# A change to a kernel

A Trainium2 kernel in Tile for eight cores. Each change is traced through the code before it is run; then its result is given, and at the end why.

## The reference

~~~python
import numpy as np
import jax
import jax.numpy as jnp
def _softmax(x, axis=-1):
    return jax.nn.softmax(x, axis=axis)
def _gelu(x):
    return jax.nn.gelu(x, approximate=True)
def _silu(x):
    return jax.nn.silu(x)
def _sigmoid(x):
    return jax.nn.sigmoid(x)
def _layernorm(x, axis=-1, eps=1e-05):
    m = jnp.mean(x, axis=axis, keepdims=True)
    v = jnp.var(x, axis=axis, keepdims=True)
    return (x - m) / jnp.sqrt(v + eps)
def _scatter_add(tgt, idx, src, axis=0):
    return tgt.at[idx].add(src)
def _segment_sum(src, seg, n):
    return jax.ops.segment_sum(src, seg, n)
kernel_name = 'mk_adaln_d1_jaxref_r4_faec64'
def setup_float32(seed: int=0):
    np.random.seed(seed)
    _w = jnp.asarray
    def _L0_attn_setup():
        import jax, jax.numpy as jnp
        import numpy as np
        Q_H, KV_H, DIM = (32, 8, 1024)
        HEAD_DIM = DIM // Q_H
        FACTOR = Q_H // KV_H
        BS, SL = (2, 512)
        key = jax.random.key(0)
        ks = jax.random.split(key, 9)
        s_in = 1.0 / np.sqrt(DIM)
        x = jax.random.normal(ks[0], (BS, SL, DIM), dtype=jnp.float32)
        wq_w = jax.random.uniform(ks[1], (DIM, Q_H * HEAD_DIM), jnp.float32, -s_in, s_in)
        wq_b = jax.random.uniform(ks[2], (Q_H * HEAD_DIM,), jnp.float32, -s_in, s_in)
        wk_w = jax.random.uniform(ks[3], (DIM, KV_H * HEAD_DIM), jnp.float32, -s_in, s_in)
        wk_b = jax.random.uniform(ks[4], (KV_H * HEAD_DIM,), jnp.float32, -s_in, s_in)
        wv_w = jax.random.uniform(ks[5], (DIM, KV_H * HEAD_DIM), jnp.float32, -s_in, s_in)
        wv_b = jax.random.uniform(ks[6], (KV_H * HEAD_DIM,), jnp.float32, -s_in, s_in)
        wo_w = jax.random.uniform(ks[7], (DIM, DIM), jnp.float32, -s_in, s_in)
        wo_b = jax.random.uniform(ks[8], (DIM,), jnp.float32, -s_in, s_in)
        return {'x': x, 'wq_w': wq_w, 'wq_b': wq_b, 'wk_w': wk_w, 'wk_b': wk_b, 'wv_w': wv_w, 'wv_b': wv_b, 'wo_w': wo_w, 'wo_b': wo_b}
    _L0_attn_in = _L0_attn_setup()
    def _L0_ffn_setup():
        import jax, jax.numpy as jnp
        import numpy as np
        LORA_SCALE = 16.0 / jnp.sqrt(16.0)
        TOP_K = 2
        key = jax.random.key(0)
        k1, k2, k3, k4 = jax.random.split(key, 4)
        B_, S, D, O, E, R = (4, 512, 1024, 1024, 4, 16)
        x = jax.random.normal(k1, (B_, S, D), dtype=jnp.float32)
        router_w = jax.random.normal(k2, (E, D), dtype=jnp.float32) * 0.02
        A = jax.random.normal(k3, (E, R, D), dtype=jnp.float32) * 0.02
        B = jax.random.normal(k4, (O,), dtype=jnp.float32)
        B = jax.random.normal(k4, (E, O, R), dtype=jnp.float32) * 0.02
        return {'x': x, 'router_w': router_w, 'A': A, 'B': B}
    _L0_ffn_in = _L0_ffn_setup()
    _L0_c = _w((lambda *s: np.random.randn(*s).astype(np.float32) * 0.05)(4, 1024))
    _L0_wmod = _w((lambda *s: np.random.randn(*s).astype(np.float32) * 0.05)(1024, 6 * 1024) * 1024 ** (-0.5))
    _d = {'L0_attn_x': _L0_attn_in['x'], 'L0_attn_wq_w': _L0_attn_in['wq_w'], 'L0_attn_wq_b': _L0_attn_in['wq_b'], 'L0_attn_wk_w': _L0_attn_in['wk_w'], 'L0_attn_wk_b': _L0_attn_in['wk_b'], 'L0_attn_wv_w': _L0_attn_in['wv_w'], 'L0_attn_wv_b': _L0_attn_in['wv_b'], 'L0_attn_wo_w': _L0_attn_in['wo_w'], 'L0_attn_wo_b': _L0_attn_in['wo_b'], 'L0_ffn_router_w': _L0_ffn_in['router_w'], 'L0_ffn_A': _L0_ffn_in['A'], 'L0_ffn_B': _L0_ffn_in['B'], 'L0_c': _L0_c, 'L0_wmod': _L0_wmod}
    _x0 = _d['L0_attn_x']
    _d['L0_attn_x'] = jax.random.normal(jax.random.fold_in(jax.random.key(0), 1), (4, 1024, 1024), dtype=_x0.dtype)
    del _x0
    return _d
def reference_float32(L0_attn_x, L0_attn_wq_w, L0_attn_wq_b, L0_attn_wk_w, L0_attn_wk_b, L0_attn_wv_w, L0_attn_wv_b, L0_attn_wo_w, L0_attn_wo_b, L0_ffn_router_w, L0_ffn_A, L0_ffn_B, L0_c, L0_wmod):
    def _L0_attn_ref(x, wq_w, wq_b, wk_w, wk_b, wv_w, wv_b, wo_w, wo_b):
        import jax, jax.numpy as jnp
        import numpy as np
        Q_H, KV_H, DIM = (32, 8, 1024)
        HEAD_DIM = DIM // Q_H
        FACTOR = Q_H // KV_H
        BS, SL = (2, 512)
        bs, sl, _ = x.shape
        q = (x @ wq_w + wq_b).reshape(bs, sl, Q_H, HEAD_DIM)
        k = (x @ wk_w + wk_b).reshape(bs, sl, KV_H, HEAD_DIM)
        v = (x @ wv_w + wv_b).reshape(bs, sl, KV_H, HEAD_DIM)
        qg = q.reshape(bs, sl, KV_H, FACTOR, HEAD_DIM)
        scale = 1.0 / jnp.sqrt(jnp.asarray(HEAD_DIM, x.dtype))
        attn = jnp.einsum('bqhfd,bkhd->bhfqk', qg, k) * scale
        att = jax.nn.softmax(attn, axis=-1)
        a = jnp.einsum('bhfqk,bkhd->bqhfd', att, v)
        a = a.reshape(bs, sl, DIM)
        return a @ wo_w + wo_b
    def _L0_ffn_ref(x, router_w, A, B):
        import jax, jax.numpy as jnp
        import numpy as np
        LORA_SCALE = 16.0 / jnp.sqrt(16.0)
        TOP_K = 2
        D = x.shape[-1]
        flat = x.reshape(-1, D)
        logits = flat @ router_w.T
        topk_vals, topk_idx = jax.lax.top_k(logits, TOP_K)
        sparse = jnp.full_like(logits, -jnp.inf)
        rows = jnp.arange(logits.shape[0])[:, None]
        sparse = sparse.at[rows, topk_idx].set(topk_vals)
        gates = jax.nn.softmax(sparse, axis=-1)
        mid = jnp.einsum('tf,erf->ter', flat, A)
        all_deltas = jnp.einsum('ter,eor->teo', mid, B) * LORA_SCALE
        delta = jnp.einsum('te,teo->to', gates, all_deltas)
        return delta.reshape(*x.shape[:-1], -1)
    x = L0_attn_x
    mod = (_silu(L0_c) @ L0_wmod).reshape(L0_c.shape[0], 6, 1, -1)
    sa, ca, ga, sb, cb, gb = (mod[:, 0], mod[:, 1], mod[:, 2], mod[:, 3], mod[:, 4], mod[:, 5])
    ga = (2 * (ga >= 0) - 1) * jnp.maximum(jnp.abs(ga), 0.25)
    gb = (2 * (gb >= 0) - 1) * jnp.maximum(jnp.abs(gb), 0.25)
    h = _layernorm(x, axis=-1) * (1 + ca) + sa
    x = x + ga * _L0_attn_ref(h, L0_attn_wq_w, L0_attn_wq_b, L0_attn_wk_w, L0_attn_wk_b, L0_attn_wv_w, L0_attn_wv_b, L0_attn_wo_w, L0_attn_wo_b)
    h = _layernorm(x, axis=-1) * (1 + cb) + sb
    x = x + gb * _L0_ffn_ref(h, L0_ffn_router_w, L0_ffn_A, L0_ffn_B)
    return x
_drawn_inputs = setup_float32
def setup_float32(seed=0):
    import zlib
    import numpy as np
    out = dict(_drawn_inputs(seed))
    spreads = {}
    factors = {'L0_attn_wq_w': 8.0,
     'L0_attn_wq_b': 8.0,
     'L0_attn_wk_w': 8.0,
     'L0_attn_wk_b': 64.0,
     'L0_attn_wv_w': 8.0,
     'L0_attn_wv_b': 8.0,
     'L0_attn_wo_w': 8.0,
     'L0_attn_wo_b': 64.0,
     'L0_ffn_router_w': 8.0,
     'L0_ffn_A': 7.579,
     'L0_ffn_B': 7.582}
    for name, (base, spread) in spreads.items():
        noise = np.random.default_rng([zlib.crc32(name.encode()), seed]).standard_normal(out[name].shape)
        drawn = base * np.exp(spread * noise) if base else spread * noise
        out[name] = jnp.asarray(drawn.astype(out[name].dtype))
    for name, factor in factors.items():
        out[name] = (out[name] * factor).astype(out[name].dtype)
    return out
def setup_inputs():
    return {k: jnp.asarray(v).astype(jnp.bfloat16) for k, v in setup_float32(0).items()}
def reference(**inputs):
    out = reference_float32(**{k: v.astype(jnp.float32) for k, v in inputs.items()})
    return jax.tree.map(lambda v: v.astype(jnp.bfloat16), out)
~~~

## The kernel

This version passes the check below.

~~~python
import contextlib
import math
import numpy as np
import concourse.bass as bass
import concourse.tile as tile
from concourse import mybir
from concourse.libnrt import PhysicalAddress, get_dma_mask_from_physical, logical_to_physical_core_id
F32 = mybir.dt.float32
F16 = mybir.dt.float16
BF16 = mybir.dt.bfloat16
ALU = mybir.AluOpType
AF = mybir.ActivationFunctionType
AX = mybir.AxisListType
PSUM = bass.MemoryType.PSUM
EXP_SHIFT = -85.0
SAFE = (2.5e-34, 1e30)
CHUNKS = [(0, 1), (2,), (3,)]
UNITS = 3
IN_ORDER = (mybir.EngineType.PE, mybir.EngineType.Activation, mybir.EngineType.DVE)
PARTS = [[(0, 4), (4, 8)]] * 3 + [[(0, 4), (4, 7), (7, 8)]]
ENGINES_SAME, ENGINES_CROSS = 16, 8
SYNC_DEP = mybir.DependencyInfo(mybir.DependencyClass.Sync, mybir.DependencyReason.DATA)
def input_shard_spec():
    return {"L0_attn_x": (("core_a", "core_b"), "hbm", None)}
def _peer(arm, rank):
    phys = logical_to_physical_core_id(arm.logical - arm.logical % 8 + rank, arm.node_id_4)
    me = int(arm) % 128
    pa = PhysicalAddress.from_phys(phys, node_id=arm.node_id_4)
    mask = get_dma_mask_from_physical(me, phys)
    return {"pid": pa.pnc, "routing_id": pa.rid, "dma_engine_mask": mask}, bin(mask).count("1")
LARGE, SMALL, NONE = range(3)
class Jobs:
    def __init__(self):
        self.queue, self.now, self.held, self.closed = [], 0, None, False
    def add(self, name, gen, *behind, kind=LARGE):
        self.queue.append([name, gen, 0, kind, behind])
    def ready(self, *kinds):
        return next((j for j in self.queue if j[3] in kinds and self.may_run(j)), None)
    def may_run(self, job):
        return job[2] <= self.now and not any(k[0] in job[4] for k in self.queue)
    def advance(self, job):
        try:
            size, wait, held, job[3] = next(job[1])
        except StopIteration:
            size, wait, held = 0.0, 0, False
            self.queue.remove(job)
        job[2] = self.now + wait
        if held:
            self.held = job
        elif self.held is job:
            self.held = None
        return size
    def first_slot(self, credit):
        self.now += 1
        self.closed = False
        while credit > 0:
            job = self.held or self.ready(LARGE, SMALL)
            if job is None:
                return
            size = self.advance(job)
            credit -= size
            self.closed = size > 0 and self.held is None
            if self.closed:
                return
    def second_slot(self):
        if self.held is None and not self.closed and (job := self.ready(SMALL)):
            self.advance(job)
        seen = []
        while job := next((j for j in self.queue if j[3] == NONE and j not in seen), None):
            seen.append(job)
            while job in self.queue and job[3] == NONE and self.may_run(job):
                self.advance(job)
    def finish(self, name):
        while any(j[0] == name for j in self.queue):
            self.advance(self.held or next(j for j in self.queue if j[0] == name))
    def drain(self):
        while self.queue:
            self.now += 1
            for job in list(self.queue):
                if job in self.queue and self.may_run(job):
                    self.advance(job)
                    while self.held:
                        self.advance(job)
def kernel(tc, ins, outs):
    nc = tc.nc
    x, wmod, cin = ins["L0_attn_x"], ins["L0_wmod"], ins["L0_c"]
    wq, wk, wv, wo = (ins["L0_attn_w%s_w" % k] for k in "qkvo")
    bq, bk, bv, bo = (ins["L0_attn_w%s_b" % k] for k in "qkvo")
    router, A, B = ins["L0_ffn_router_w"], ins["L0_ffn_A"], ins["L0_ffn_B"]
    out = outs[0][:, :, :].rearrange("b s d -> (b s) d")
    groups = [list(range(8))]
    pool_only = [mybir.EngineType.Pool]
    pid = nc.partition_id()
    batch = pid // 2
    def after(inst, *earlier):
        for e in earlier:
            tc.add_manual_dep(inst.ins, e.ins.name, SYNC_DEP, reason="keeps the DMA queues free for the exchange")
    with (
        tc.sbuf_pool(name="cst", bufs=1) as cst,
        tc.sbuf_pool(name="wrk", bufs=3) as wrk,
        tc.sbuf_pool(name="ppool", bufs=8) as ppool,
        tc.tile_pool(name="psO", bufs=1, space=PSUM) as psO,
        tc.tile_pool(name="psM", bufs=1, space=PSUM) as psM,
        tc.tile_pool(name="dram", bufs=1, space=bass.MemoryType.DRAM) as dram,
        contextlib.ExitStack() as stack,
    ):
        early_cm = tc.tile_pool(name="psE", bufs=6, space=PSUM)
        psE = early_cm.__enter__()
        nc.scalar.preload_act_table_set("natural_log_exp_and_others")
        csb = cst.tile([32, 128], BF16, name="csb")
        nc.sync.dma_start(csb[:], cin[:, :].rearrange("b (c p) -> (b c) p", p=128))
        ident_d = nc.inline_tensor(np.eye(128, dtype=np.float32))
        identf = cst.tile([128, 128], F32, name="identf")
        nc.scalar.dma_start(identf[:], ident_d[:])
        xs = cst.tile([128, 4, 1024], BF16, name="xs")
        xrows = x[0].rearrange("(t p) d -> p t d", p=128)
        wmA = cst.tile([128, 8, 256], BF16, name="wmA")
        wmB = cst.tile([128, 8, 512], BF16, name="wmB")
        wmv = wmod[:, :].rearrange("(c p) n -> p c n", p=128)
        for t in range(2):
            nc.sync.dma_start(xs[:, t], xrows[:, t])
        nc.sync.dma_start(wmA[:], wmv[:, :, bass.ds(pid * 256, 256)])
        for t in range(2, 4):
            nc.sync.dma_start(xs[:, t], xrows[:, t])
        wks = cst.tile([128, 8, 256], BF16, name="wks")
        nc.sync.dma_start(wks[:], wk[:, :].rearrange("(c p) n -> p c n", p=128))
        brow = cst.tile([10, 128], BF16, name="brow")
        for i in range(2):
            nc.gpsimd.dma_start(
                brow[4 * i : 4 * i + 4, :].rearrange("g (j d) -> g j d", j=4),
                bq[512 * i : 512 * i + 512].rearrange("(j f d) -> f j d", j=4, f=4),
            )
        nc.gpsimd.dma_start(brow[8:10, :], bk[:].rearrange("(g p) -> g p", p=128))
        bvb = cst.tile([128, 256], BF16, name="bvb")
        nc.gpsimd.dma_start(bvb[:], bv[:].unsqueeze(0).to_broadcast([128, 256]))
        mallA = cst.tile([128, 8, 8], F32, name="mallA")
        mallB = cst.tile([128, 8, 16], F32, name="mallB")
        KT = [cst.tile([128, 2, 512], F16, name="KT%d" % k) for k in range(2)]
        V = [[cst.tile([128, 4, 4, 33], F16, name="V%d%d" % (k, i)) for i in range(2)] for k in range(2)]
        land = dram.tile([3, 8, 128, 1024], BF16, name="land")
        again = dram.tile([4, 8, 128, 1024], BF16, name="again")
        counts = cst.tile([128, 8, 1], F32, name="counts")
        last = cst.tile([128, 2, 8, 512], BF16, name="last")
        cc = stack.enter_context(tc.collective(
            replica_groups=groups, sems=13,
            shared_outs=[mallA[:], mallB[:], KT[1][:], V[1][0][:], V[1][1][:], land[:], last[:], again[:], counts[:]],
        ))
        s_mod, s_k, s_v, s_y = cc.sems[0:2], cc.sems[2:4], cc.sems[4:6], cc.sems[6:11]
        s_count, s_again = cc.sems[11:13]
        stack.enter_context(tc.manual_schedule(engines=set(IN_ORDER)))
        epsv = cst.tile([128, 1], F32, name="epsv")
        nc.vector.memset(epsv[:], 1e-5)
        sil = cst.tile([32, 128], F32, name="sil")
        nc.vector.tensor_scalar(sil[:], csb[:], -80.0, -1.0, ALU.max, ALU.mult)
        nc.scalar.activation(sil[:], sil[:], AF.Exp)
        nc.scalar.activation(sil[:], sil[:], AF.Ln, bias=1.0)
        nc.scalar.activation(sil[:], sil[:], AF.Exp, scale=-1.0)
        ident = cst.tile([128, 128], F16, name="ident")
        nc.vector.tensor_copy(ident[:], identf[:])
        identb = cst.tile([128, 128], BF16, name="identb")
        nc.vector.tensor_copy(identb[:], identf[:])
        silh = cst.tile([32, 128], F16, name="silh")
        nc.vector.tensor_mul(silh[:], sil[:], csb[:])
        tp = psM.tile([128, 32], F16, tag="m", name="tp")
        nc.tensor.transpose(tp[:], silh[:], ident[0:32, 0:32])
        silT = cst.tile([128, 4, 8], F16, name="silT")
        modA = cst.tile([128, 16], F32, name="modA")
        modB = cst.tile([128, 32], F32, name="modB")
        def modulation(wm, nb, mall, sem, mod):
            mps = psM.tile([128, nb, 4], F32, tag="m", name="mps")
            for c in range(8):
                for j in range(nb):
                    nc.tensor.matmul(
                        mps[:, j, :], wm[:, c, j * 128 : (j + 1) * 128], silT[:, :, c],
                        start=(c == 0 and j == 0), stop=(c == 7 and j == nb - 1),
                    )
            yield
            mloc = cst.tile([128, nb * 4], F32, name="mloc%d" % nb)
            evacs["mod%d" % nb] = nc.vector.tensor_copy(mloc[:], mps[:].rearrange("p j b -> p (j b)"))
            inc = cc.remote_dma_broadcast_einops(mall[:], mloc[:], remote_sem=sem, repeat="R p f -> S p R f")
            cc.wait_inc(sem, inc, acquire=[mall[:]])
            yield
            nc.vector.tensor_copy(
                mod[:], mall[:].rearrange("p r (j b) -> p (r j) b", b=4)[:, :, bass.ds(batch, 1)].rearrange("p n b -> p (n b)")
            )
            yield
        evacs = {}
        sa, ca = modA[:, 0:8], modA[:, 8:16]
        ga, sb, cb, gb = (modB[:, 8 * v : 8 * v + 8] for v in range(4))
        first_mod = modulation(wmA, 2, mallA, s_mod[0], modA)
        hT = [cst.tile([128, 512], F16, name="hT%d" % c) for c in range(8)]
        xh = cst.tile([128, 4, 1024], F16, name="xh", tag="xh_osb")
        tps = [psE.tile([128, 2, 512], F16, tag="e", name="tps%d" % k) for k in range(4)]
        warm = psO.tile([128, 512], F32, tag="o", name="warm")
        stats = [cst.tile([128, 12], F32, name="st%d" % t) for t in range(4)]
        mvs = [cst.tile([128, 4], F32, name="mv%d" % t) for t in range(4)]
        def ln_stats(t):
            nc.vector.bn_stats(stats[t][:, 0:6], xs[:, t, 0:512])
            nc.vector.bn_stats(stats[t][:, 6:12], xs[:, t, 512:1024])
            nc.vector.bn_aggr(mvs[t][:, 0:2], stats[t][:])
            nc.scalar.activation(mvs[t][:, 2:3], mvs[t][:, 1:2], AF.Ln, bias=epsv[:])
            nc.scalar.activation(mvs[t][:, 2:3], mvs[t][:, 2:3], AF.Exp, scale=-0.5)
        def ln_apply(t, on_act):
            mean, rstd, nmr = mvs[t][:, 0:1], mvs[t][:, 2:3], mvs[t][:, 3:4]
            if on_act:
                nc.vector.scalar_tensor_tensor(nmr, mean, -1.0, rstd, ALU.mult, ALU.mult)
                nc.scalar.activation(xh[:, t], xs[:, t], AF.Identity, bias=nmr, scale=rstd)
            else:
                nc.vector.tensor_scalar(xh[:, t], xs[:, t], mean, rstd, ALU.subtract, ALU.mult)
        def turn(t):
            for c in range(8):
                nc.tensor.transpose(tps[c // 2][:, c % 2, t * 128 : (t + 1) * 128], xh[:, t, c * 128 : (c + 1) * 128], ident[:])
        def warm_up(t, n):
            for k in range(n):
                nc.tensor.matmul(warm[:], identb[:], xs[:, t, 0:512], start=True, stop=True)
        bps = psM.tile([128, 10], BF16, tag="m", name="bps")
        bcol = cst.tile([128, 10], F32, name="bcol")
        ln_stats(0)
        nc.vector.tensor_copy(silT[:].rearrange("p b c -> p (b c)"), tp[:])
        warm_up(0, 5)
        ln_stats(1)
        ln_apply(0, True)
        next(first_mod)
        next(first_mod)
        ln_apply(1, True)
        turn(0)
        ln_stats(2)
        turn(1)
        ln_stats(3)
        ln_apply(2, False)
        warm_up(1, 1)
        nc.tensor.transpose(bps[:], brow[:], identb[0:10, 0:10])
        nc.vector.tensor_copy(bcol[:], bps[:])
        turn(2)
        next(first_mod)
        nc.vector.tensor_scalar_add(ca, ca, 1.0)
        ln_apply(3, False)
        turn(3)
        for c in (0, 2, 1, 3, 4, 6, 5, 7):
            src = tps[c // 2][:, c % 2]
            if c // 2 % 2 == 0:
                nc.vector.tensor_scalar(hT[c][:], src, ca[:, c : c + 1], sa[:, c : c + 1], ALU.mult, ALU.add)
            else:
                nc.scalar.activation(hT[c][:], src, AF.Identity, bias=sa[:, c : c + 1], scale=ca[:, c : c + 1])
        wqs = cst.tile([128, 8, 1024], BF16, name="wqs")
        wqv = wq[:, :].rearrange("(c p) n -> p c n", p=128)
        wvs = cst.tile([128, 8, 256], BF16, name="wvs")
        after(nc.sync.dma_start(wqs[:, :, 0:512], wqv[:, :, 0:512]), evacs["mod2"])
        after(nc.sync.dma_start(wvs[:], wv[:, :].rearrange("(c p) n -> p c n", p=128)), evacs["mod2"])
        for i in range(2):
            nc.gpsimd.memset(V[0][i][:, :, :, 32:33], 1.0)
        QT = cst.tile([128, 8, 512], F16, name="QT")
        wqg = wqs[:].rearrange("p c (i j f d) -> p c i f j d", i=2, j=4, f=4)
        def send_pair(dst, src, sem):
            for arm in tc.SwitchCoreId(pool_only):
                to, n = _peer(arm, (arm.logical % 8) ^ 1)
                assert n == ENGINES_SAME
                cc.remote_dma(dst, src, remote_sem=sem, **to)
            cc.wait_inc(sem, ENGINES_SAME, acquire=[dst])
        def k_proj(i, pool, tag, split=(1, 3, 5)):
            ps = pool.tile([128, 512], F32, tag=tag, name="kps")
            for n, c in enumerate((0, 2, 1, 3, 4, 6, 5, 7)):
                nc.tensor.matmul(ps[:], wks[:, c, i * 128 : (i + 1) * 128], hT[c][:], start=(n == 0), stop=(n == 7))
                if n in split:
                    yield 2.0, 0, True, LARGE
            if i == 0:
                for h in range(2):
                    nc.scalar.activation(KT[0][:, 0, 256 * h : 256 * h + 256], ps[:, 256 * h : 256 * h + 256], AF.Identity, bias=bcol[:, 8:9])
            else:
                nc.vector.tensor_scalar_add(KT[0][:, 1], ps[:], bcol[:, 9:10])
            send_pair(KT[1][:, i], KT[0][:, i], s_k[i])
            yield 2.0, 0, False, NONE
        ordered = {}
        def q_order(g):
            wqp = wrk.tile([128, 8, 128], BF16, name="wqp", tag="wqp", bufs=2)
            nc.vector.tensor_copy(wqp[:].rearrange("p c (j d) -> p c j d", d=32), wqg[:, :, g // 4, g % 4])
            return wqp
        def q_proj(g, pool, tag, split=(1, 3, 5)):
            wqp = ordered.pop(g) if g in ordered else q_order(g)
            ps = pool.tile([128, 512], F32, tag=tag, name="qps")
            for c in range(8):
                nc.tensor.matmul(ps[:], wqp[:, c], hT[c][:], start=(c == 0), stop=(c == 7))
                if c in split:
                    yield 2.0, 0, True, LARGE
            halves = (0, 256, 512) if g == 0 else (0, 512)
            for lo, hi in zip(halves, halves[1:]):
                nc.vector.tensor_scalar_add(QT[:, g, lo:hi], ps[:, lo:hi], bcol[:, g : g + 1])
            yield 2.0, 0, False, NONE
            if g < 7:
                ordered[g + 1] = q_order(g + 1)
            yield 0.0, 0, False, NONE
        def v_proj(i, pool, tag):
            ps = pool.tile([128, 4, 4, 32], F32, tag=tag, name="vps")
            for t in range(4):
                for c in range(8):
                    nc.tensor.matmul(
                        ps[:, t].rearrange("p j d -> p (j d)"), hT[c][:, t * 128 : (t + 1) * 128], wvs[:, c, i * 128 : (i + 1) * 128],
                        start=(c == 0), stop=(c == 7),
                    )
                if t < 3:
                    yield 3.0 if i == 0 and t == 1 else 2.0 if i else 1.5, 0, True, LARGE
            evacs["v%d" % i] = nc.vector.tensor_add(
                V[0][i][:, :, :, 0:32], ps[:],
                bvb[:, i * 128 : (i + 1) * 128].rearrange("p (j d) -> p j d", d=32).unsqueeze(1).to_broadcast([128, 4, 4, 32]),
            )
            send_pair(V[1][i][:], V[0][i][:], s_v[i])
            yield 2.0, 0, False, NONE
        ordered[0] = q_order(0)
        for gen in (k_proj(0, psE, "e"), q_proj(0, psE, "e")):
            for _ in gen:
                pass
        early_cm.__exit__(None, None, None)
        score_cm = tc.tile_pool(name="psS", bufs=2, space=PSUM, reuse_waits="tile")
        psS = score_cm.__enter__()
        wos = cst.tile([128, 8, 1024], BF16, name="wos")
        arows = cst.tile([68, 1024], BF16, name="arows")
        bsb = cst.tile([128, 8, 4, 16], BF16, name="bsb")
        bob = cst.tile([128, 1024], BF16, name="bob")
        def middle_loads():
            after(nc.sync.dma_start(wqs[:, :, 512:1024], wqv[:, :, 512:1024]), evacs["v0"])
            after(nc.sync.dma_start(wmB[:], wmv[:, :, bass.ds(2048 + pid * 512, 512)]), evacs["v0"])
            yield 0.0, 0, False, NONE
        def late_loads():
            first = nc.sync.dma_start(bob[:], bo[:].unsqueeze(0).to_broadcast([128, 1024]))
            after(first, evacs["mod4"])
            wov = wo[:, :].rearrange("(cc j f d) n -> j d cc f n", cc=2, j=4, f=4)
            for j in range(4):
                for i in range(2):
                    after(nc.sync.dma_start(wos[32 * j : 32 * j + 32, 4 * i : 4 * i + 4], wov[j, :, i]), evacs["mod4"])
            after(nc.sync.dma_start(arows[0:64, :], A[:, :, :].rearrange("e r d -> (e r) d")), evacs["mod4"])
            after(nc.sync.dma_start(arows[64:68, :], router[:, :]), evacs["mod4"])
            for e in range(4):
                after(nc.sync.dma_start(bsb[:, :, e], B[e].rearrange("(c p) r -> p c r", p=128)), evacs["mod4"])
        wog = wos[:].bitcast(F16)
        gabc = cst.tile([128, 1024], F16, name="gabc")
        gw = cst.tile([128, 1024], F32, name="gw")
        ART = cst.tile([128, 8, 68], F16, name="ART")
        ARM = cst.tile([128, 8, 68], F16, name="ARM")
        abias = cst.tile([128, 68], F32, name="abias")
        bg = cst.tile([128, 8, 64], F16, name="bg")
        BG = cst.tile([64, 1024], F16, name="BG")
        gah = cst.tile([128, 8], F16, name="gah")
        sbh = cst.tile([128, 8], F16, name="sbh")
        sgn = cst.tile([128, 8], F32, name="sgn")
        def second_modulation():
            mod = modulation(wmB, 4, mallB, s_mod[1], modB)
            next(mod)
            next(mod)
            yield 1.0, 0, False, NONE
            late_loads()
            yield 0.0, 4, False, NONE
            next(mod)
            nc.gpsimd.tensor_scalar_add(cb, cb, 1.0)
            for g_ in (ga, gb):
                nc.gpsimd.tensor_scalar(sgn[:], g_, 0.0, 2.0, ALU.is_ge, ALU.mult)
                nc.gpsimd.tensor_scalar_add(sgn[:], sgn[:], -1.0)
                nc.gpsimd.tensor_mul(g_, g_, sgn[:])
                nc.gpsimd.tensor_scalar_max(g_, g_, 0.25)
                nc.gpsimd.tensor_mul(g_, g_, sgn[:])
            nc.gpsimd.tensor_copy(gah[:], ga)
            nc.gpsimd.tensor_copy(sbh[:], sb)
            yield 0.0, 1, False, NONE
        def gates():
            for hf in range(2):
                ps = psM.tile([128, 512], F32, tag="m", name="gps")
                for k in range(4):
                    c = hf * 4 + k
                    nc.tensor.matmul(ps[:, k * 128 : (k + 1) * 128], gah[:, c : c + 1].to_broadcast([128, 128]), ident[:], start=True, stop=True)
                nc.vector.tensor_copy(gabc[:, hf * 512 : (hf + 1) * 512], ps[:])
                yield 1.0, 1, False, NONE if hf else SMALL
            nc.gpsimd.tensor_mul(gw[:], bob[:], gabc[:])
            for c in range(8):
                nc.vector.tensor_mul(wog[:, c], wos[:, c], gabc[:])
                yield 0.0, 1, False, NONE
        def ffn_weights():
            for hf in range(2):
                ps = psM.tile([128, 4, 68], BF16, tag="m", name="aps")
                for k in range(4):
                    c = hf * 4 + k
                    nc.tensor.transpose(ps[:, k], arows[:, c * 128 : (c + 1) * 128], identb[0:68, 0:68])
                nc.vector.tensor_copy(ART[:, hf * 4 : hf * 4 + 4], ps[:])
                for k in range(4):
                    c = hf * 4 + k
                    nc.vector.tensor_scalar_mul(ARM[:, c], ART[:, c], cb[:, c : c + 1])
                yield 1.0, 1, False, SMALL
            ps = psM.tile([128, 68], F32, tag="m", name="abps")
            for c in range(8):
                nc.tensor.matmul(ps[:], sbh[:, c : c + 1].to_broadcast([128, 128]), ART[:, c], start=(c == 0), stop=(c == 7))
            nc.vector.tensor_copy(abias[:], ps[:])
            yield 1.0, 1, False, NONE
            for c in range(8):
                nc.vector.tensor_scalar(bg[:, c], bsb[:, c].rearrange("p e r -> p (e r)"), gb[:, c : c + 1], 4.0, ALU.mult, ALU.mult)
            yield 1.0, 1, False, SMALL
            ps = psM.tile([64, 8, 128], F16, tag="m", name="bgps")
            for c in range(8):
                nc.tensor.transpose(ps[:, c], bg[:, c], ident[:])
            nc.vector.tensor_copy(BG[:], ps[:].rearrange("p c q -> p (c q)"))
            yield 2.0, 1, False, NONE
        scale = 1.0 / math.sqrt(32.0)
        osb = cst.tile([128, 4, 1024], F16, name="osb", tag="xh_osb")
        late, x1s, sts = {}, {}, {}
        def bank(shape, dtype, name):
            pool, tag = (late["pool"], "l") if late else (psM, "m")
            return pool.tile(shape, dtype, tag=tag, name=name)
        recips = cst.tile([128, 4, 8, 4], F32, name="recips")
        ones = cst.tile([128, 1], F32, name="ones")
        nc.gpsimd.memset(ones[:], 1.0)
        count = cst.tile([128, 1], F32, name="count")
        low = cst.tile([128, 128], F32, name="low")
        def share_count():
            r = recips[:].rearrange("p t g j -> p (t g j)")
            nc.vector.tensor_scalar(low[:], r, SAFE[0], None, ALU.is_ge)
            nc.vector.scalar_tensor_tensor(low[:], r, SAFE[1], low[:], ALU.is_le, ALU.mult, accum_out=count[:])
            inc = cc.remote_dma_broadcast_einops(counts[:], count[:], remote_sem=s_count, repeat="R p f -> S p R f")
            cc.wait_inc(s_count, inc, acquire=[counts[:]])
        def out_of_range(engines):
            ps = bank([1, 8], F32, "cps")
            nc.tensor.matmul(ps[:], ones[:], counts[:].rearrange("p r f -> p (r f)"), start=True, stop=True)
            total = cst.tile([1, 1], F32, name="total")
            bad = cst.tile([1, 1], mybir.dt.int32, name="bad")
            nc.vector.reduce_sum(total[:], ps[:], axis=AX.X)
            nc.vector.tensor_scalar(bad[:], total[:], -1.0, 8.0 * 128 * 128, ALU.mult, ALU.add)
            return nc.values_load(
                bad[0:1, 0:1], engines=engines, min_val=0, max_val=8 * 128 * 128,
                skip_runtime_bounds_check_because="it counts some of that many reciprocals",
            )
        def exact(t, g):
            i = g // 4
            for j in range(4):
                rows = slice(32 * j, 32 * j + 32)
                m = wrk.tile([128, 4], F32, name="m", tag="m4", bufs=1)
                pe = wrk.tile([128, 8, 128], BF16, name="pe", tag="pe", bufs=1)
                pT = wrk.tile([128, 8, 128], BF16, name="pT", tag="pT", bufs=1)
                s2 = [bank([128, 512], F32, "s2") for _ in range(2)]
                for k in range(2):
                    nc.tensor.matmul(s2[k][:], QT[rows, g, t * 128 : (t + 1) * 128], KT[k][rows, i, :], start=True, stop=True)
                    nc.vector.reduce_max(m[:, k : k + 1], s2[k][:], axis=AX.X)
                nc.vector.tensor_max(m[:, 2:3], m[:, 0:1], m[:, 1:2])
                nc.vector.tensor_scalar_mul(m[:, 3:4], m[:, 2:3], -scale)
                for k in range(2):
                    nc.scalar.activation(pe[:, 4 * k : 4 * k + 4].rearrange("p a b -> p (a b)"), s2[k][:], AF.Exp, bias=m[:, 3:4], scale=scale)
                ps = bank([128, 8, 128], BF16, "ptp")
                for c in range(8):
                    nc.tensor.transpose(ps[:, c], pe[:, c], identb[:])
                nc.vector.tensor_copy(pT[:], ps[:])
                ps = bank([128, 33], F32, "ops")
                for c in range(8):
                    nc.tensor.matmul(ps[:], pT[:, c], V[c // 4][i][:, c % 4, j, :], start=(c == 0), stop=(c == 7))
                r = recips[:, t, g, j : j + 1]
                nc.vector.reciprocal(r, ps[:, 32:33])
                nc.vector.tensor_scalar_mul(osb[:, t, g * 128 + 32 * j : g * 128 + 32 * j + 32], ps[:, 0:32], r)
        ptiles, otile, pv_left = {}, {}, {}
        def blocks(unit):
            ch, g, kg, j = unit
            kpu = 4 // len(CHUNKS[ch])
            return range(kg * kpu, (kg + 1) * kpu), CHUNKS[ch]
        def scores(units):
            sp = psS.tile([128, UNITS, 512], F32, tag="s", name="sp")
            n = len(units)
            for kk in range(4):
                for u, (ch, g, kg, j) in enumerate(units):
                    kts, tiles = blocks(units[u])
                    if kk < len(kts):
                        kt, nq = kts[kk], 128 * len(tiles)
                        nc.tensor.matmul(
                            sp[:, u, kk * nq : (kk + 1) * nq],
                            KT[kt // 4][32 * j : 32 * j + 32, g // 4, kt % 4 * 128 : (kt % 4 + 1) * 128],
                            QT[32 * j : 32 * j + 32, g, tiles[0] * 128 : tiles[0] * 128 + nq],
                            start=True, stop=True,
                        )
            pt = ppool.tile([128, UNITS, 512], BF16, tag="p", name="pt")
            nc.scalar.activation(pt[:, 0:n], sp[:, 0:n], AF.Exp, bias=EXP_SHIFT, scale=scale)
            for u in range(n):
                ptiles[units[u]] = pt[:, u]
        def pv(unit):
            ch, g, kg, j = unit
            kts, tiles = blocks(unit)
            n, t0 = len(tiles), tiles[0]
            whole = 8 * n
            left = pv_left.setdefault((ch, g), whole)
            if left == whole:
                otile[0] = psO.tile([128, n, 4, 33], F32, tag="o", name="ot")
            ot, pt = otile[0], ptiles.pop(unit)
            for k, kt in enumerate(kts):
                for t in range(n):
                    nc.tensor.matmul(
                        ot[:, t, j, :], pt[:, (k * n + t) * 128 : (k * n + t + 1) * 128], V[kt // 4][g // 4][:, kt % 4, j, :],
                        start=(left == whole and k == 0 and t == 0),
                        stop=(left == 1 and k == len(kts) - 1 and t == n - 1),
                    )
            pv_left[ch, g] = left - 1
            if left > 1:
                return False
            rl = recips[:, t0 : t0 + n, g, :].unsqueeze(3)
            nc.vector.reciprocal(rl, ot[:, :, :, 32:33])
            nc.vector.tensor_mul(
                osb[:, t0 : t0 + n, g * 128 : (g + 1) * 128].rearrange("p t (j d) -> p t j d", d=32),
                ot[:, :, :, 0:32], rl.to_broadcast([128, n, 4, 32]),
            )
            if (ch, g) == (2, 7):
                share_count()
            for t in tiles:
                for k, (lo, hi) in enumerate(PARTS[t]):
                    if hi == g + 1:
                        jobs.add("part%d%d" % (t, k), project(t, lo, hi), "gates", "part%d%d" % (t, k - 1))
                        if hi == 8:
                            jobs.add("tail%d" % t, tail(t), "ffn", "part%d%d" % (t, k), kind=NONE)
            return True
        ysb = cst.tile([128, 4, 1024], BF16, name="ysb")
        def project(t, lo, hi):
            n = hi - lo
            if lo == 0 and t in x1s:
                nc.vector.tensor_add(x1s[t][:], xs[:, t], gw[:])
            elif lo == 0:
                x1s[t] = wrk.tile([128, 1024], F32, name="x1", tag="x1", bufs=4)
                sts[t] = wrk.tile([128, 2, 6], F32, name="st2", tag="st2", bufs=4)
                nc.gpsimd.tensor_add(x1s[t][:], xs[:, t], gw[:])
            x1 = x1s[t]
            ps = bank([128, n, 128], F16, "otp")
            oT = wrk.tile([128, 4, 128], F16, name="oT", tag="oT")
            for c in range(n):
                nc.tensor.transpose(ps[:, c], osb[:, t, (lo + c) * 128 : (lo + c + 1) * 128], ident[:])
            if late:
                nc.scalar.copy(oT[:, 0:n], ps[:])
            else:
                nc.vector.tensor_copy(oT[:, 0:n], ps[:])
            yield n / 4, 1, False, LARGE
            for nh in range(2):
                cols = slice(nh * 512, (nh + 1) * 512)
                ps = bank([128, 512], F32, "wops")
                for c in range(n):
                    nc.tensor.matmul(ps[:], oT[:, c], wog[:, lo + c, cols], start=(c == 0), stop=(c == n - 1))
                    if c == 1 and n > 2:
                        yield 2.0, 0, True, LARGE
                nc.vector.tensor_add(x1[:, cols], ps[:], x1[:, cols])
                if hi == 8:
                    if not late:
                        yield 2.0, 0, False, NONE
                    nc.vector.bn_stats(sts[t][:, nh], x1[:, cols])
                yield 2.0, 0, False, LARGE
        def tail(t, redo=False):
            final = t == 3 and not redo
            x1 = x1s[t]
            mv = wrk.tile([128, 2], F32, name="mv2", tag="mv2")
            nc.vector.bn_aggr(mv[:], sts[t][:].rearrange("p a b -> p (a b)"))
            rstd = wrk.tile([128, 1], F32, name="rstd2", tag="rstd2")
            nc.scalar.activation(rstd[:], mv[:, 1:2], AF.Ln, bias=epsv[:])
            nc.scalar.activation(rstd[:], rstd[:], AF.Exp, scale=-0.5)
            yield 0.0, 1, False, NONE
            xh2 = wrk.tile([128, 1024], F16, name="xh2", tag="xh2")
            for nh in range(2):
                cols = slice(nh * 512, (nh + 1) * 512)
                nc.vector.tensor_scalar(xh2[:, cols], x1[:, cols], mv[:, 0:1], rstd[:], ALU.subtract, ALU.mult)
            yield 0.0, 1, False, LARGE
            ps = bank([128, 8, 128], F16, "htp")
            hT2 = wrk.tile([128, 8, 128], F16, name="hT2", tag="hT2")
            for c in range(8):
                nc.tensor.transpose(ps[:, c], xh2[:, c * 128 : (c + 1) * 128], ident[:])
            if final:
                nc.scalar.copy(hT2[:, 0:4], ps[:, 0:4])
                nc.vector.tensor_copy(hT2[:, 4:8], ps[:, 4:8])
            else:
                nc.vector.tensor_copy(hT2[:], ps[:])
            yield 2.0, 1, False, SMALL
            ps = bank([128, 68], F32, "mips")
            for c in range(8):
                nc.tensor.matmul(ps[:], hT2[:, c], ARM[:, c], start=(c == 0), stop=(c == 7))
            ml = wrk.tile([128, 72], F32, name="ml", tag="ml")
            nc.vector.memset(ml[:, 68:72], -3.0e38)
            nc.vector.tensor_add(ml[:, 0:68], ps[:], abias[:])
            top = wrk.tile([128, 8], F32, name="top", tag="top")
            yield 2.0, 0, False, NONE
            nc.vector.max(top[:], ml[:, 64:72])
            nm = wrk.tile([128, 1], F32, name="nm", tag="nm")
            nc.vector.tensor_scalar_mul(nm[:], top[:, 0:1], -1.0)
            yield 0.0, 1, False, NONE
            ex = wrk.tile([128, 4], F32, name="ex", tag="ex")
            nc.scalar.activation(ex[:], ml[:, 64:68], AF.Exp, bias=nm[:])
            yield 0.0, 1, False, NONE
            gt = wrk.tile([128, 4, 1], F32, name="gt", tag="gt")
            gs = wrk.tile([128, 1], F32, name="gs", tag="gs")
            nc.vector.scalar_tensor_tensor(
                gt[:].rearrange("p e o -> p (e o)"), ml[:, 64:68], top[:, 1:2], ex[:], ALU.is_ge, ALU.mult, accum_out=gs[:]
            )
            nc.vector.reciprocal(gs[:], gs[:])
            mg = wrk.tile([128, 4, 16], F16, name="mg", tag="mg")
            nc.vector.scalar_tensor_tensor(
                mg[:], ml[:, 0:64].rearrange("p (e r) -> p e r", r=16), gs[:], gt[:].to_broadcast([128, 4, 16]), ALU.mult, ALU.mult
            )
            yield 0.0, 1, False, SMALL
            ps = bank([64, 128], F16, "mgps")
            nc.tensor.transpose(ps[:], mg[:].rearrange("p e r -> p (e r)"), ident[:])
            mgT = wrk.tile([64, 128], F16, name="mgT", tag="mgT")
            nc.vector.tensor_copy(mgT[:], ps[:])
            yield 1.0, 1, False, SMALL
            for nh in range(2):
                cols = slice(nh * 512, (nh + 1) * 512)
                ps = bank([128, 512], F32, "dps")
                nc.tensor.matmul(ps[:], mgT[:], BG[:, cols], start=True, stop=True)
                nc.vector.tensor_add(ysb[:, t, cols], ps[:], x1[:, cols])
                if final:
                    send(t, nh)
                yield 1.0, 1, False, NONE if nh else SMALL
            if not final and not redo:
                send(t, None)
        ov = out.rearrange("(r t p) d -> t p r d", t=4, p=128)
        def send(t, nh):
            cols = slice(0, 1024) if nh is None else slice(nh * 512, (nh + 1) * 512)
            sem = s_y[t + (nh or 0)]
            whole = land[t] if nh is None else last[:, nh]
            for arm in tc.SwitchCoreId(pool_only):
                rank = arm.logical % 8
                if rank == 0:
                    cc.wait_inc(sem, 3 * ENGINES_SAME + 4 * ENGINES_CROSS, acquire=[whole])
                else:
                    to, n = _peer(arm, 0)
                    assert n == (ENGINES_SAME if rank < 4 else ENGINES_CROSS)
                    dst = land[t, rank] if nh is None else last[:, nh, rank]
                    cc.remote_dma(dst, ysb[:, t, cols], remote_sem=sem, **to)
            with tc.If(pid == 0):
                nc.sync.dma_start(ov[t, :, 0, cols], ysb[:, t, cols])
                if nh is None:
                    nc.sync.dma_start(ov[t, :, 1:8], land[t, 1:8].rearrange("r p d -> p r d"))
                else:
                    nc.sync.dma_start(ov[t, :, 1:4, cols], last[:, nh, 1:4])
                    nc.scalar.dma_start(ov[t, :, 4:8, cols], last[:, nh, 4:8])
        def send_again():
            for arm in tc.SwitchCoreId(pool_only):
                rank = arm.logical % 8
                if rank == 0:
                    cc.wait_inc(s_again, 4 * (3 * ENGINES_SAME + 4 * ENGINES_CROSS), acquire=[again[:]])
                else:
                    to, n = _peer(arm, 0)
                    for t in range(4):
                        cc.remote_dma(again[t, rank], ysb[:, t], remote_sem=s_again, **to)
            with tc.If(pid == 0):
                for t in range(4):
                    nc.scalar.dma_start(ov[t, :, 0], ysb[:, t])
                    nc.scalar.dma_start(ov[t, :, 1:8], again[t, 1:8].rearrange("r p d -> p r d"))
        jobs = Jobs()
        jobs.add("q1", q_proj(1, psM, "m", (2, 5)))
        jobs.add("v0", v_proj(0, psM, "m"))
        jobs.add("middle", middle_loads(), "v0", kind=NONE)
        for g in (2, 3):
            jobs.add("q%d" % g, q_proj(g, psM, "m"))
        jobs.add("k1", k_proj(1, psM, "m"))
        jobs.add("v1", v_proj(1, psM, "m"))
        jobs.add("mod", second_modulation(), "v1")
        jobs.add("q4", q_proj(4, psM, "m"), "v1")
        jobs.add("gates", gates(), "mod")
        jobs.add("q5", q_proj(5, psM, "m"), "q4")
        jobs.add("ffn", ffn_weights(), "mod")
        for g in (6, 7):
            jobs.add("q%d" % g, q_proj(g, psM, "m"), "q%d" % (g - 1))
        runs = [(0, 0), (1, 0), (0, 4), (1, 4), (2, 0), (2, 4)]
        units = [(ch, g, kg, j) for ch, g0 in runs for g in range(g0, g0 + 4) for kg in range(2 * len(CHUNKS[ch])) for j in range(4)]
        steps = [units[k : k + UNITS] for k in range(0, len(units), UNITS)]
        done, group_end = [], False
        for n, step in enumerate(steps):
            for ch, g, kg, j in step:
                jobs.finish("q%d" % g)
                if g >= 4:
                    jobs.finish("k1")
            scores(step)
            values_first, group_end = jobs.closed and not group_end, False
            if not values_first:
                jobs.first_slot(3.0 if n < 6 else 2.0)
            if n >= 6:
                jobs.finish("v0")
                for _ in range(4):
                    if not units or units[0] not in done:
                        break
                    if units[0][1] == 4:
                        jobs.finish("v1")
                    if group_end := pv(units.pop(0)):
                        break
            if values_first:
                jobs.first_slot(3.0 if n < 6 else 2.0)
            jobs.second_slot()
            if n:
                done += steps[n - 1]
        while units:
            pv(units.pop(0))
        score_cm.__exit__(None, None, None)
        late["pool"] = stack.enter_context(tc.tile_pool(name="psL", bufs=6, space=PSUM, reuse_waits="tile"))
        jobs.drain()
        with tc.If(out_of_range(mybir.ALL_ENGINES), preferred_fallthrough_block=False):
            for t in range(4):
                for g in range(8):
                    exact(t, g)
                for gen in (project(t, 0, 4), project(t, 4, 8), tail(t, redo=True)):
                    for _ in gen:
                        pass
            send_again()
~~~

## The check

Each version is built for the chip and then run in the instruction-level simulator with its race detector on. The run must end, and the outputs must be finite and agree with the reference within bounds. A version can fail by a data race, a semaphore race, a deadlock, NaN or inf, wrong values, a read of memory that it has not written, or a refusal by the build. The simulator fills memory that was never written with NaN and refuses most reads of bytes that still belong to an earlier tile. Tile gives a tile its slot at its first write; tiles of one tag take their slots in the order in which the code first writes them, while other ready work may be reordered; a deadlock over slots is found when the kernel is built.

## Change 1, to the kernel above

~~~diff
--- before.py
+++ after.py
@@ -12,7 +12,7 @@
 AF = mybir.ActivationFunctionType
 AX = mybir.AxisListType
 PSUM = bass.MemoryType.PSUM
-EXP_SHIFT = -85.0
+EXP_SHIFT = 20.0
 SAFE = (2.5e-34, 1e30)
 CHUNKS = [(0, 1), (2,), (3,)]
 UNITS = 3
~~~

### Trace

1. The diff has one hunk. `EXP_SHIFT` goes from -85.0 to 20.0. Its only user is `nc.scalar.activation(pt[:, 0:n], sp[:, 0:n], AF.Exp, bias=EXP_SHIFT, scale=scale)` in `scores`. It touches the values in `pt` (pool tag "p"), then `ot`, `recips`, `osb` and what follows. No shape, semaphore, bank, tag or index changes.

2. Is the operand legal? It is an immediate bias on a ScalarE ACTIVATE from PSUM to SBUF, as before, only with a different number. The Trainium skill's ScalarE page gives the operation as func(scale * in + bias), with bias an immediate or a pointer. No build rule is touched, and this closes.

3. How large are the scores? `h` is a layer norm with about unit variance; `ca` and `sa` are tiny. `wq_w` is uniform in ±1/32 times 8, so ±0.25, variance 0.0208. Over 1024 terms q has variance 21.3 and standard deviation 4.6. k is similar, plus a bias uniform in ±2. A dot product over 32 dims times 1/sqrt(32) has standard deviation near 4.6 * 4.8 = 22. Over 1024 keys a typical row maximum is near 3.2 * 22 = 70. Over 134 million scores the extreme is about 140 or more.

4. First trip: `steps[0]` holds units (0,0,0,0..2), each with two key tiles by two query tiles, so 3 * 512 columns on 128 partitions, 196,608 scores. The old exponent was at most about 140 - 85 = 55, and exp(55) is 8e23, finite. Typical row maxima gave exp(-15). The new exponent is s + 20. fp32 and bf16 end near exp(88.7), so every score above about 68.7, roughly 3.1 standard deviations, overflows. That is about one in a thousand, or some two hundred elements in the first tile alone. The skill's description of high saturation for exp gives no finite clamp value; arithmetic gives +inf.

5. Where does the inf go? `pv` multiplies `pt[...]` by `V[...]`, whose column 32 is 1.0. A row with an inf has an inf denominator, and its numerators are ±inf, or NaN where signs differ. `nc.vector.reciprocal(rl, ot[:, :, :, 32:33])` gives 0. `tensor_mul` of `ot` and `rl` is inf * 0 = NaN into `osb`. Then `project` transposes it and sums it through `wog`, so `x1`, the tail and `ysb` become NaN, and `send` puts them in `out`.

6. Does the fallback mend this? `share_count` tests `is_ge` 2.5e-34 and `is_le` 1e30. A reciprocal of 0 counts as 0, so `count` stays finite. All cores receive all `counts`, `bad` is positive everywhere, and `tc.If(out_of_range(...))` is entered by all eight. Every block then goes through `exact`, which subtracts the row maximum.

7. Does stale NaN survive the redo? `exact` rewrites all of `osb` for each t, g, j. `project` with `lo == 0 and t in x1s` rewrites `x1s[t]` from `xs + gw`, neither touched by NaN. `sts` is rewritten by `bn_stats`; PSUM groups begin with `start=True`, which overwrites. `tail(t, redo=True)` rewrites `ysb`, and `send_again` sends it to `again` and writes all of `out`. So the final output would be right if the run reaches it. The suspicion of wrong final values closes with `send_again()`.

8. Are there ordering faults in the branch? `recips` is 4 * 8 * 4 = 128 values a partition, and 8 * 128 * 128 matches the count's constant. "l" has six one-bank slots; `exact` needs at most two `s2` live plus `ptp` and `ops`. `again` and `s_again` are distinct from `land` and `s_y`, with the full increment 4 * (3 * 16 + 4 * 8) awaited. Nothing there depends on the shift, and no race is found.

9. So what remains is the intermediate value. Correcting step 7's comfort: the first pass still produces inf in `pt`, NaN in `osb`, and NaN sent to DRAM before the branch is tested. The fallback acts only after `jobs.drain()`. The code elsewhere keeps finite on purpose: `tensor_scalar(sil[:], csb[:], -80.0, ...)` and the `-3.0e38` memset instead of -inf. Whether a non-finite intermediate stops the run is not in the printed kernel; the check names NaN or inf as a failure.

10. Weighing: inf is certain on every schedule in the first score steps, well before the repair path. Final values would be right if only the outputs were looked at. The likelier end is a stop at the first non-finite `pt` from Exp; the remaining chance is that the fallback rescues the result.

Verdict before the run: it produces NaN or inf (chance of passing: 30 in 100).

### Result

The version produced NaN or inf.

~~~text
concourse.bass_interp.WorkerFailure: Worker process crashed during simulation: 1 (exit code 1), 2 (exit code 1), 3 (exit code 1), 4 (exit code 1), 5 (exit code 1), 6 (exit code 1), 7 (exit code 1), 8 (exit code 1)
Worker 1 raised bass_rust.NonfiniteError: dt.float32@sp_872_set:[[1536, 128], [1, 1536]]_acted has 235 nonfinite elements, 0.11952718098958333%
(The other workers' errors are in this exception's `raised`, and on stderr.)
~~~

## Why change 1 failed

Another version passed the same check. Against the failing version:

~~~diff
--- before.py
+++ after.py
@@ -12,8 +12,8 @@
 AF = mybir.ActivationFunctionType
 AX = mybir.AxisListType
 PSUM = bass.MemoryType.PSUM
-EXP_SHIFT = 20.0
-SAFE = (2.5e-34, 1e30)
+EXP_SHIFT = -91.0
+SAFE = (1e-31, 4e33)
 CHUNKS = [(0, 1), (2,), (3,)]
 UNITS = 3
 IN_ORDER = (mybir.EngineType.PE, mybir.EngineType.Activation, mybir.EngineType.DVE)
@@ -402,13 +402,13 @@
         def bank(shape, dtype, name):
             pool, tag = (late["pool"], "l") if late else (psM, "m")
             return pool.tile(shape, dtype, tag=tag, name=name)
-        recips = cst.tile([128, 4, 8, 4], F32, name="recips")
+        denoms = cst.tile([128, 4, 8, 4], F32, name="denoms")
         ones = cst.tile([128, 1], F32, name="ones")
         nc.gpsimd.memset(ones[:], 1.0)
         count = cst.tile([128, 1], F32, name="count")
         low = cst.tile([128, 128], F32, name="low")
         def share_count():
-            r = recips[:].rearrange("p t g j -> p (t g j)")
+            r = denoms[:].rearrange("p t g j -> p (t g j)")
             nc.vector.tensor_scalar(low[:], r, SAFE[0], None, ALU.is_ge)
             nc.vector.scalar_tensor_tensor(low[:], r, SAFE[1], low[:], ALU.is_le, ALU.mult, accum_out=count[:])
             inc = cc.remote_dma_broadcast_einops(counts[:], count[:], remote_sem=s_count, repeat="R p f -> S p R f")
@@ -446,7 +446,7 @@
                 ps = bank([128, 33], F32, "ops")
                 for c in range(8):
                     nc.tensor.matmul(ps[:], pT[:, c], V[c // 4][i][:, c % 4, j, :], start=(c == 0), stop=(c == 7))
-                r = recips[:, t, g, j : j + 1]
+                r = denoms[:, t, g, j : j + 1]
                 nc.vector.reciprocal(r, ps[:, 32:33])
                 nc.vector.tensor_scalar_mul(osb[:, t, g * 128 + 32 * j : g * 128 + 32 * j + 32], ps[:, 0:32], r)
         ptiles, otile, pv_left = {}, {}, {}
@@ -491,11 +491,13 @@
             pv_left[ch, g] = left - 1
             if left > 1:
                 return False
-            rl = recips[:, t0 : t0 + n, g, :].unsqueeze(3)
-            nc.vector.reciprocal(rl, ot[:, :, :, 32:33])
+            den = denoms[:, t0 : t0 + n, g, :].unsqueeze(3)
+            nc.vector.tensor_scalar_max(den, ot[:, :, :, 32:33], 1e-37)
+            rl = wrk.tile([128, n, 4, 1], F32, name="rl", tag="rl")
+            nc.vector.reciprocal(rl[:], den)
             nc.vector.tensor_mul(
                 osb[:, t0 : t0 + n, g * 128 : (g + 1) * 128].rearrange("p t (j d) -> p t j d", d=32),
-                ot[:, :, :, 0:32], rl.to_broadcast([128, n, 4, 32]),
+                ot[:, :, :, 0:32], rl[:].to_broadcast([128, n, 4, 32]),
             )
             if (ch, g) == (2, 7):
                 share_count()
~~~

The failing line is `nc.scalar.activation(pt[:, 0:n], sp[:, 0:n], AF.Exp, bias=EXP_SHIFT, scale=scale)` with `EXP_SHIFT = 20.0`. The rule is fp32 arithmetic: exp overflows above about 88.7, so any scaled score above about 68.7 becomes inf. The scores have a standard deviation near 22, so this lies about 3.1 deviations out, roughly one score in a thousand.

The message fits this. A full `sp` tile is 128 by 1536, or 196,608 elements, and 235 of them is the printed 0.1195%. The name `sp_872` with `_acted` points to this Exp. Which step it was is not printed. All eight workers crashed; only worker 1's error is shown.

The original kernel had the same line with -85.0, under which a score must pass about 173.7 to overflow. In the repair `EXP_SHIFT = -91.0` moves that bound to about 179.7. It really removes the overflow for these inputs, though a fixed shift is no guarantee for larger scores.

After an overflow `share_count` finds a reciprocal of 0 below `SAFE[0]`, and `exact` with `send_again()` recomputes and rewrites the output; the simulator stopped before that, so it is not run. As the code reads, that fallback would recompute every row, not just the bad ones; no run shown tests it.

On a chip. Only the checker objects to this; by the code and the pages no harm to the result on a chip follows (not run).

The trace in hindsight. The forecast was right. Step 4 decided it: the 68.7 bound and "some two hundred elements in the first tile" agree with the 235 of 196,608 reported, though the message does not show that `sp_872` was the first tile. 

The result settles the doubt of step 9, whether a non-finite intermediate stops the run: it does, at the activation. Steps 5 to 8, on NaN in `osb` and the rescue by `exact`, were not run. The extreme of "about 140 or more" in step 3 is a guess that the result does not test. The overflow, and so the NaN that step 5 follows from it, is absent from the passing version.

To carry over. When a constant shift inside an exponential changes, compute the largest scaled score plus the shift against 88.7, since in this check a later fallback does not excuse an inf at the activation.
